# A change to a kernel

A Trainium2 kernel in Tile for eight cores. Each change is traced through the code before it is run; then its result is given, and at the end why.

## The inputs

From the reference program:

~~~python
kernel_name = 'mk_xattn_ffn_d1_seqx_r4_fa5268'
~~~

The reference program's inputs, by name, type and shape, before any split over the cores:

~~~text
x: bfloat16 [16, 512, 256]
ctx_768: bfloat16 [16, 1601, 192]
L0_xattn_Wq: bfloat16 [256, 256]
L0_xattn_Wk: bfloat16 [192, 256]
L0_xattn_Wv: bfloat16 [192, 256]
L0_xattn_Wo: bfloat16 [256, 256]
L0_xattn_bo: bfloat16 [256]
L0_ffn_w_gate: bfloat16 [704, 256]
L0_ffn_w_up: bfloat16 [704, 256]
L0_ffn_w_down: bfloat16 [256, 704]
~~~

## The kernel

This version passes the check below. Lines that stand in the diff are not repeated here, as marked.

~~~python
from concourse import mybir
import concourse.bass as bass
from concourse.masks import make_identity
A = mybir.AluOpType
AF = mybir.ActivationFunctionType
AX = mybir.AxisListType
F32 = mybir.dt.float32
BF = mybir.dt.bfloat16
I32 = mybir.dt.int32
PSUM = bass.MemoryType.PSUM
B = 2
N = 512
M = 1601
NCH = 13
MT = 65
D = 256
C = 192
FF = 704
# ... lines 19 to 52 stand in the diff
        self.ident_f = k.tile([128, 128], F32, name="ident_f")
        self.mhalf = k.tile([128, 4], F32, name="mhalf")
        nc.gpsimd.memset(self.mhalf[:], -0.5)
        make_identity(nc, self.ident_b[:])
        nc.gpsimd.tensor_copy(out=self.ident_f[:], in_=self.ident_b[:])
        self.wz = k.tile([128, 512], BF, name="wz")
        nc.vector.memset(self.wz[:], 0.0)
    def load(self):
        nc, k, ins = self.nc, self.keep, self.ins
        self.xs, self.cs = [], []
        for b in range(B):
            self.xs.append(k.tile([128, 4, D], BF, name=f"xs{b}"))
            self.cs.append(k.tile([128, NCH, C], BF, name=f"cs{b}"))
        self.wq_r = k.tile([128, 2, D], BF, name="wq_r")
        self.wk_r = k.tile([128, 2, D], BF, name="wk_r")
        self.wv = k.tile([128, 2, D], BF, name="wv")
        self.wo = k.tile([128, 2, D], BF, name="wo")
        self.bo = k.tile([128, D], BF, name="bo")
        def ld_x(b, eng):
            eng.dma_start(out=self.xs[b][:], in_=ins["x"][b].rearrange("(t p) d -> p t d", p=128))
        def ld_c(b, eng, eng2):
            src = ins["ctx_768"][b][0:1536].rearrange("(p c) k -> p c k", c=12)
            for i, e in ((0, eng), (1, eng2)):
                e.dma_start(out=self.cs[b][:, 6 * i:6 * i + 6, :], in_=src[:, 6 * i:6 * i + 6, :])
            eng2.dma_start(out=self.cs[b][0:MT, 12, :], in_=ins["ctx_768"][b][1536:M])
        ld_x(0, nc.sync)
        ld_c(0, nc.scalar, nc.sync)
        nc.scalar.dma_start(out=self.wk_r[:, 0, :], in_=ins["L0_xattn_Wk"][0:128])
        nc.scalar.dma_start(out=self.wk_r[64:128, 1, :], in_=ins["L0_xattn_Wk"][128:C])
        nc.sync.dma_start(out=self.wq_r[:], in_=ins["L0_xattn_Wq"][:, :].rearrange("(k p) e -> p k e", p=128))
        nc.scalar.dma_start(out=self.wv[:, 0, :], in_=ins["L0_xattn_Wv"][0:128])
        nc.vector.memset(self.wv[0:64, 1, :], 0.0)
        nc.scalar.dma_start(out=self.wv[64:128, 1, :], in_=ins["L0_xattn_Wv"][128:C])
        ld_x(1, nc.sync)
        ld_c(1, nc.sync, nc.sync)
        nc.sync.dma_start(out=self.wo[:], in_=ins["L0_xattn_Wo"][:, :].rearrange("(k p) e -> p k e", p=128))
        nc.sync.dma_start(out=self.bo[:], in_=ins["L0_xattn_bo"][:].unsqueeze(0).to_broadcast([128, D]))
        self.wg_r = k.tile([128, 6, D], BF, name="wg_r")
        self.wu_r = k.tile([128, 6, D], BF, name="wu_r")
        self.wd_r = k.tile([128, 2, FF], BF, name="wd_r")
        for t, nm in ((self.wg_r, "L0_ffn_w_gate"), (self.wu_r, "L0_ffn_w_up")):
            nc.sync.dma_start(out=t[:, 0:5, :], in_=ins[nm][0:640].rearrange("(i p) k -> p i k", p=128))
            nc.sync.dma_start(out=t[0:64, 5, :], in_=ins[nm][640:FF])
        nc.sync.dma_start(out=self.wd_r[:], in_=ins["L0_ffn_w_down"][:, :].rearrange("(i p) k -> p i k", p=128))
    def pads(self):
        nc, k = self.nc, self.keep
        self.wq = k.tile([128, 2, 16, 32], BF, name="wq")
        self.wk = k.tile([128, 2, 16, 32], BF, name="wk")
        nc.vector.memset(self.wk[:], 0.0)
        nc.vector.memset(self.wq[:], 0.0)
        nc.vector.tensor_copy(out=self.wk[:, 0, :, 0:16], in_=self.wk_r[:, 0, :].rearrange("p (h d) -> p h d", d=16))
        nc.vector.tensor_copy(out=self.wk[64:128, 1, :, 0:16], in_=self.wk_r[64:128, 1, :].rearrange("p (h d) -> p h d", d=16))
        for i in range(2):
            nc.vector.tensor_scalar(out=self.wq[:, i, :, 0:16], in0=self.wq_r[:, i, :].rearrange("p (h d) -> p h d", d=16),
                                    scalar1=0.25, scalar2=None, op0=A.mult)
        self.va = [k.tile([128, NCH, 16, 17], BF, name=f"va{b}") for b in range(B)]
        for b in range(B):
            nc.gpsimd.memset(self.va[b][:, :, :, 16:17], 1.0)
    def ln(self, src, P, T, dst, tag):
        nc, w = self.nc, self.work
        st = w.tile([128, T, 6], F32, name="ln_st" + tag, tag="ln_st" + tag)
# ... lines 114 to 134 stand in the diff
        cT0, cT1 = self.cT[b] = (self.work.tile([128, M], BF, name="cT0", tag="cT0", bufs=1),
                                 self.work.tile([128, M], BF, name="cT1", tag="cT1", bufs=1))
        for part, (dst, w0, pw) in enumerate(((cT0, 0, 128), (cT1, 64, 128))):
            for c0 in range(0, NCH, 8):
                ps = self.ps_m([128, 1024], BF)
# ... lines 140 to 160 stand in the diff
        nc, k = self.nc, self.keep
        cT0, cT1 = self.cT[b]
        xT = self.xT[b]
        qt = self.qT[b][g] = k.tile([128, N], BF, name=f"qT{b}{g}")
# ... lines 165 to 186 stand in the diff
        for c0 in range(0, NCH, 2):
            nc2 = min(2, NCH - c0)
            ps = self.ps_m([128, 512], F32)
# ... lines 190 to 201 stand in the diff
            pairs = [(sg * per + gl, c) for c in range(NCH) for gl in range(per)]
# ... lines 203 to 213 stand in the diff
                g, c = bk["pairs"][q]
                nc.tensor.matmul(s[:, i * 512 + q * W:i * 512 + (q + 1) * W], lhsT=self.kT[bk["b"]][r, g, c * 128:c * 128 + 128],
                                 rhs=self.qT[bk["b"]][g][r, bk["n0"]:bk["n0"] + W], start=True, stop=True)
        return s
    def exp(self, un, s):
        p = self.pp.tile([128, 1536], BF, name="p", tag="p")
        self.nc.scalar.activation(out=p[:, 0:512 * len(un)], in_=s[:, 0:512 * len(un)], func=AF.Exp)
        return p
    def av(self, un, p):
        nc = self.nc
        done = None
        W = un[0]["W"]
        per = 512 // W
        cut = next((i + 1 for i, bk in enumerate(un) if bk["last"] and bk["j"] == 3), len(un))
        for lo, hi in ((0, cut), (cut, len(un))):
            for q in range(per):
                for i in range(lo, hi):
                    bk = un[i]
                    j, b = bk["j"], bk["b"]
                    g, c = bk["pairs"][q]
                    mm = 128 if c < 12 else MT
                    gl = g % per
                    nc.tensor.matmul(self.o[32 * j:32 * j + 17, gl * W:(gl + 1) * W], lhsT=self.va[b][0:mm, c, 4 * g + j, :],
                                     rhs=p[0:mm, i * 512 + q * W:i * 512 + (q + 1) * W], start=bk["first"] and q == 0, stop=c == NCH - 1,
                                     skip_group_check=True)
            if hi > lo and un[hi - 1]["last"] and un[hi - 1]["j"] == 3:
                done = un[hi - 1]
                self.norm_a(done)
        return done
    def norm_a(self, bk):
        bk["os"] = os = self.work.tile([128, 512], F32, name="os", tag="os")
        self.nc.vector.tensor_copy(out=os[:], in_=self.o[:])
    def norm_b(self, bk):
        nc, w, os = self.nc, self.work, bk["os"]
        b, W, sg = bk["b"], bk["W"], bk["sg"]
        ps = self.ps_m([128, 512], F32)
        for t in range(4):
            nc.tensor.transpose(ps[:, t * 128:(t + 1) * 128], os[:, t * 128:(t + 1) * 128], self.ident_f[:])
        v = ps[:].rearrange("p (t h e) -> p t h e", t=4, h=4)
        rc = w.tile([128, 4, 4], F32, name="rc", tag="rc")
        nc.vector.reciprocal(out=rc[:], in_=v[:, :, :, 16])
        nt = W // 128
        per = 512 // W
        for gl in range(per):
            g = sg * per + gl
            t0 = bk["n0"] // 128
            for tl in range(nt):
                i = gl * nt + tl
                nc.vector.tensor_tensor(out=self.on[b][:, t0 + tl, 64 * g:64 * g + 64].rearrange("p (h d) -> p h d", d=16),
                                        in0=v[:, i, :, 0:16], in1=rc[:, i, :].unsqueeze(2).to_broadcast([128, 4, 16]), op=A.mult)
        yield
    def w_quant(self):
# ... lines 266 to 357 stand in the diff
        nc, tc = self.nc, self.tc
        mine, every = self.mine[b][:, t0:t0 + nt, :], self.every.tile([128, 8, nt * D], BF, name=f"every{b}{t0}")
        with tc.collective(replica_groups=[list(range(8))], shared_outs=[every[:]], sems=1) as cc:
            (recv,) = cc.sems
            cc.remote_dma_broadcast_einops(every[:], mine.rearrange("p t d -> p (t d)"), remote_sem=recv, repeat="R p f -> S p R f")
            cc.wait_inc(recv, 16, acquire=[every[:]])
        ov = self.out[:, :, :].rearrange("(r b) (t p) d -> b p r t d", b=B, p=128)[b]
        ev = every[:].rearrange("p r (t d) -> p r t d", t=nt)
        for r in range(8):
            nc.sync.dma_start(out=ov[:, r, t0:t0 + nt], in_=ev[:, r])
    def drain(self, gen):
        for _ in gen:
            pass
    def main(self):
        nc = self.nc
        stream = []
        for b, n0, W in ((0, 0, 512), (1, 0, 256), (1, 256, 128), (1, 384, 128)):
            stream += list(self.phase(b, n0, W))
        units = []
        while stream:
            nb = 2 if len(units) % 2 else 3
            while any(a["W"] != stream[0]["W"] for a in stream[:nb]):
# ... lines 380 to 464 stand in the diff
        tc = self.tc
        with (
            tc.tile_pool(name="keep", bufs=1) as self.keep,
            tc.tile_pool(name="work", bufs=2) as self.work,
            tc.tile_pool(name="pp", bufs=4) as self.pp,
            tc.tile_pool(name="every", bufs=1) as self.every,
            tc.tile_pool(name="pso", bufs=1, space=PSUM) as self.pso,
            tc.tile_pool(name="psm", bufs=2, space=PSUM) as self.psm,
        ):
# ... lines 474 to 479 stand in the diff
                self.nc.vector.memset(self.kT[b][:, :, 1600:NCH * 128], 0.0)
            self.mine = [k.tile([128, 4, D], BF, name=f"mine{b}") for b in range(B)]
            self.on = [k.tile([128, 4, D], BF, name=f"on{b}") for b in range(B)]
            self.o = self.pso.tile([128, 512], F32, name="o")
            self.load()
            self.consts()
            self.nc.vector.memset(self.o[:], 0.0)
            self.pads()
            self.startup = True
            self.tail = False
            with tc.tile_pool(name="pst", bufs=5, space=PSUM) as self.psm_cur:
                for _ in range(10):
                    ps = self.ps_m([128, 512], F32)
                    self.nc.tensor.matmul(ps[:], lhsT=self.wz[:, 0:128], rhs=self.wz[:], start=True, stop=True)
                self.drain(self.ctx_T(0))
                self.drain(self.x_T(0))
                self.drain(self.qk(0, 0))
                self.drain(self.k_tail(0))
                self.v0 = self.vproj(0)
                next(self.v0)
                next(self.v0)
            self.startup = False
            self.psm_cur = self.psm
            with tc.tile_pool(name="pss", bufs=1, space=PSUM, reuse_waits="tile") as self.pss:
                with tc.manual_schedule(engines={mybir.EngineType.PE, mybir.EngineType.Activation}):
                    done = self.main()
            self.tail = True
            with tc.tile_pool(name="pst2", bufs=5, space=PSUM, reuse_waits="tile") as self.psm_cur:
                self.drain(self.norm_b(done))
                self.drain(self.ffn(1, 3))
                self.gather(1, 2, 2)
def kernel(tc, ins, outs):
    Kern(tc, ins, outs).run()
~~~

## The check

Each version is built for the chip and then run in the instruction-level simulator with its race detector on. The run must end, and the outputs must be finite and agree with the reference within bounds. A version can fail by a data race, a semaphore race, a deadlock, NaN or inf, wrong values, a read of memory that it has not written, or a refusal by the build. The simulator fills memory that was never written with NaN and refuses most reads of bytes that still belong to an earlier tile. Tile gives a tile its slot at its first write; tiles of one tag take their slots in the order in which the code first writes them, while other ready work may be reordered; a deadlock over slots is found when the kernel is built.

## Change 1, to the kernel above

~~~diff
--- before.py
+++ after.py
@@ -19,34 +19,76 @@
 def input_shard_spec():
     core = ("core_a", "core_b", "hbm")
     return {"x": (core, None, None), "ctx_768": (core, None, None)}
+def elems(ap):
+    n = 1
+    for s in ap.shape[1:]:
+        n *= s
+    return n
+class Meter:
+    def __init__(self, eng, cost, key, rate):
+        self.eng, self.cost, self.key, self.rate = eng, cost, key, rate
+    def __getattr__(self, name):
+        fn = getattr(self.eng, name)
+        def call(*args, **kw):
+            out = kw.get("out", args[0] if args else None)
+            aps = [a for a in (out, kw.get("in_"), kw.get("in0"), kw.get("in1")) if hasattr(a, "shape")]
+            self.cost[self.key] += self.rate(name, out, aps)
+            return fn(*args, **kw)
+        return call
+def dve_rate(name, out, aps):
+    n = max(elems(a) for a in aps)
+    bf = all(a.dtype == BF for a in aps)
+    if name == "reciprocal":
+        r = 8.3
+    elif name in ("tensor_copy", "tensor_scalar", "memset"):
+        r = 0.3 if bf else 0.6
+    elif name == "tensor_tensor":
+        r = 0.55 if bf else 1.04
+    else:
+        r = 1.04
+    return 0.09 + n * r * 1e-3
+def pool_rate(name, out, aps):
+    return 0.1 + max(elems(a) for a in aps) * 2.1e-3
+def pe_rate(name, out, aps):
+    return elems(out)
 class Kern:
     def __init__(self, tc, ins, outs):
         self.tc, self.nc, self.ins, self.out = tc, tc.nc, ins, outs[0]
-    def quant(self, src, P, F, dst, pre, pool_tt):
-        nc, w = self.nc, self.work
+        self.cost = dict(dve=0.0, pool=0.0, pe=0, m=0)
+        self.V = Meter(tc.nc.vector, self.cost, "dve", dve_rate)
+        self.G = Meter(tc.nc.gpsimd, self.cost, "pool", pool_rate)
+        self.T = Meter(tc.nc.tensor, self.cost, "pe", pe_rate)
+    def quant(self, src, P, F, dst, pre, pool, sfx=""):
+        w, V, G = self.work, self.V, self.G
         nb = F // 16
         blk = lambda ap: ap.rearrange("p (b k) -> p b k", k=16)
         bc = lambda ap: ap.unsqueeze(2).to_broadcast([P, nb, 16])
-        tt = nc.gpsimd.tensor_tensor if pool_tt else nc.vector.tensor_tensor
-        am = w.tile([P, nb], F32, name="q_am", tag="q_am")
-        sc = w.tile([P, nb], F32, name="q_sc", tag="q_sc")
-        r = w.tile([P, nb], F32, name="q_r", tag="q_r")
-        v = w.tile([P, F], F32, name="q_v", tag="q_v")
-        e = w.tile([P, F], I32, name="q_e", tag="q_e", bufs=1)
-        m = w.tile([P, F], BF, name="q_m", tag="q_m")
-        t = w.tile([P, F], BF, name="q_t", tag="q_t")
-        q = w.tile([P, F], BF, name="q_q", tag="q_q")
-        nc.vector.tensor_reduce(out=am[:], in_=blk(src), axis=AX.X, op=A.max, apply_absolute_value=True)
-        nc.vector.tensor_scalar(out=sc[:], in0=am[:], scalar1=pre / 6.0, scalar2=1e-12, op0=A.mult, op1=A.max)
-        nc.vector.reciprocal(out=r[:], in_=sc[:])
-        nc.vector.tensor_scalar(out=r[:], in0=r[:], scalar1=pre * (1.0 - 2.0 ** -20), scalar2=None, op0=A.mult)
-        tt(out=blk(v[:]), in0=blk(src), in1=bc(r[:]), op=A.mult)
-        nc.vector.tensor_scalar(out=e[:], in0=v[:].bitcast(I32), scalar1=0x7F800000, scalar2=None, op0=A.bitwise_and)
-        nc.vector.tensor_scalar(out=m[:], in0=e[:].bitcast(F32), scalar1=1.0, scalar2=96.0, op0=A.max, op1=A.mult)
-        tt(out=t[:], in0=v[:], in1=m[:], op=A.add)
-        nc.vector.tensor_tensor(out=q[:], in0=t[:], in1=m[:], op=A.subtract)
-        tt = nc.gpsimd.tensor_tensor if pool_tt is True else nc.vector.tensor_tensor
-        tt(out=blk(dst), in0=blk(q[:]), in1=bc(sc[:]), op=A.mult)
+        am = w.tile([P, nb], F32, name="q_am", tag="q_am" + sfx, bufs=1 if sfx else 2)
+        sc = w.tile([P, nb], F32, name="q_sc", tag="q_sc" + sfx, bufs=1 if sfx else 2)
+        r = w.tile([P, nb], F32, name="q_r", tag="q_r" + sfx, bufs=1 if sfx else 2)
+        v = w.tile([P, F], F32, name="q_v", tag="q_v" + sfx, bufs=1 if sfx else 2)
+        e = w.tile([P, F], I32, name="q_e", tag="q_e" + sfx, bufs=1)
+        m = w.tile([P, F], BF, name="q_m", tag="q_m" + sfx, bufs=1 if sfx else 2)
+        t = w.tile([P, F], BF, name="q_t", tag="q_t" + sfx, bufs=1 if sfx else 2)
+        q = w.tile([P, F], BF, name="q_q", tag="q_q" + sfx, bufs=1 if sfx else 2)
+        V.tensor_reduce(out=am[:], in_=blk(src), axis=AX.X, op=A.max, apply_absolute_value=True)
+        V.tensor_scalar(out=sc[:], in0=am[:], scalar1=pre / 6.0, scalar2=1e-12, op0=A.mult, op1=A.max)
+        V.reciprocal(out=r[:], in_=sc[:])
+        V.tensor_scalar(out=r[:], in0=r[:], scalar1=pre * (1.0 - 2.0 ** -20), scalar2=None, op0=A.mult)
+        yield
+        (G if pool > 0 else V).tensor_tensor(out=blk(v[:]), in0=blk(src), in1=bc(r[:]), op=A.mult)
+        if pool > 0:
+            yield
+        V.tensor_scalar(out=e[:], in0=v[:].bitcast(I32), scalar1=0x7F800000, scalar2=None, op0=A.bitwise_and)
+        V.tensor_scalar(out=m[:], in0=e[:].bitcast(F32), scalar1=1.0, scalar2=96.0, op0=A.max, op1=A.mult)
+        yield
+        (G if pool > 1 else V).tensor_tensor(out=t[:], in0=v[:], in1=m[:], op=A.add)
+        if pool > 1:
+            yield
+        V.tensor_tensor(out=q[:], in0=t[:], in1=m[:], op=A.subtract)
+        if pool > 2:
+            yield
+        (G if pool > 2 else V).tensor_tensor(out=blk(dst), in0=blk(q[:]), in1=bc(sc[:]), op=A.mult)
     def consts(self):
         nc, k = self.nc, self.keep
         self.ident_b = k.tile([128, 128], BF, name="ident_b")
@@ -114,21 +156,24 @@
         mv = w.tile([128, T, 2], F32, name="ln_mv" + tag, tag="ln_mv" + tag)
         rs = w.tile([128, T], F32, name="ln_rs" + tag, tag="ln_rs" + tag)
         for t in range(T):
-            nc.vector.bn_stats(out=st[:, t, :], in_=src(t))
+            self.V.bn_stats(out=st[:, t, :], in_=src(t))
         for t in range(T):
-            nc.vector.bn_aggr(out=mv[:, t, :], in_=st[:, t, :])
-        nc.vector.tensor_scalar(out=rs[:], in0=mv[:, :, 1], scalar1=1e-5, scalar2=None, op0=A.add)
-        nc.gpsimd.tensor_tensor(out=rs[:], in0=rs[:], in1=self.mhalf[:, 0:T], op=A.pow)
+            self.V.bn_aggr(out=mv[:, t, :], in_=st[:, t, :])
+        self.V.tensor_scalar(out=rs[:], in0=mv[:, :, 1], scalar1=1e-5, scalar2=None, op0=A.add)
+        yield
+        self.G.tensor_tensor(out=rs[:], in0=rs[:], in1=self.mhalf[:, 0:T], op=A.pow)
+        yield
         for t in range(T):
-            nc.vector.tensor_scalar(out=dst(t), in0=src(t), scalar1=mv[:, t, 0:1], scalar2=rs[:, t:t + 1],
+            self.V.tensor_scalar(out=dst(t), in0=src(t), scalar1=mv[:, t, 0:1], scalar2=rs[:, t:t + 1],
                                     op0=A.subtract, op1=A.mult)
     def evict(self, out, in_):
         self.ev += 1
         if self.ev % 2 and self.startup:
             self.nc.scalar.copy(out=out, in_=in_)
         else:
-            self.nc.vector.tensor_copy(out=out, in_=in_)
+            self.V.tensor_copy(out=out, in_=in_)
     def ps_m(self, shape, dt):
+        self.cost["m"] += 1
         return self.psm_cur.tile(shape, dt, name="pm", tag="m")
     def ctx_T(self, b):
         nc, k = self.nc, self.keep
@@ -140,21 +185,22 @@
                 tot = 0
                 for c in range(c0, min(NCH, c0 + 8)):
                     mm = 128 if c < 12 else MT
-                    nc.tensor.transpose(ps[0:pw, (c - c0) * 128:(c - c0) * 128 + mm], self.cs[b][0:mm, c, w0:w0 + pw],
+                    self.T.transpose(ps[0:pw, (c - c0) * 128:(c - c0) * 128 + mm], self.cs[b][0:mm, c, w0:w0 + pw],
                                         self.ident_b[0:mm, 0:mm])
                     tot += mm
                 self.evict(dst[0:pw, c0 * 128:c0 * 128 + tot], ps[0:pw, 0:tot])
-                yield
+                yield "go"
+        yield
     def x_T(self, b):
         nc, w = self.nc, self.work
         xn = w.tile([128, 4, D], BF, name="xn", tag="xn", bufs=1)
         self.xT[b] = w.tile([128, 2, N], BF, name="xT", tag="xT", bufs=1)
-        self.ln(lambda t: self.xs[b][:, t, :], 128, 4, lambda t: xn[:, t, :], "1")
+        yield from self.ln(lambda t: self.xs[b][:, t, :], 128, 4, lambda t: xn[:, t, :], "1")
         yield
         ps = self.ps_m([128, 1024], BF)
         for kk in range(2):
             for t in range(4):
-                nc.tensor.transpose(ps[:, kk * 512 + t * 128:kk * 512 + (t + 1) * 128], xn[:, t, kk * 128:(kk + 1) * 128], self.ident_b[:])
+                self.T.transpose(ps[:, kk * 512 + t * 128:kk * 512 + (t + 1) * 128], xn[:, t, kk * 128:(kk + 1) * 128], self.ident_b[:])
         self.evict(self.xT[b][:].rearrange("p k n -> p (k n)"), ps[:])
         yield
     def qk(self, b, g):
@@ -165,22 +211,24 @@
         for m0 in range(0, 1536, 512):
             ps = self.ps_m([128, 512], F32)
             for i, ct in enumerate((cT0, cT1)):
-                nc.tensor.matmul(ps[:], lhsT=self.wk[:, i, 4 * g:4 * g + 4, :], rhs=ct[:, m0:m0 + 512], start=i == 0, stop=i == 1)
+                self.T.matmul(ps[:], lhsT=self.wk[:, i, 4 * g:4 * g + 4, :], rhs=ct[:, m0:m0 + 512], start=i == 0, stop=i == 1)
             self.evict(self.kT[b][:, g, m0:m0 + 512], ps[:])
-            yield
+            yield "go"
         ps = self.ps_m([128, N], F32)
         for kk in range(2):
-            nc.tensor.matmul(ps[:], lhsT=self.wq[:, kk, 4 * g:4 * g + 4, :], rhs=xT[:, kk, :], start=kk == 0, stop=kk == 1)
+            self.T.matmul(ps[:], lhsT=self.wq[:, kk, 4 * g:4 * g + 4, :], rhs=xT[:, kk, :], start=kk == 0, stop=kk == 1)
         self.evict(qt[:], ps[:])
-        yield
+        self.ready.add(("q", b, g))
+        yield "go"
     def k_tail(self, b):
         nc = self.nc
         ps = self.ps_m([128, 512], F32)
         for g in range(4):
             for i, ct in enumerate(self.cT[b]):
-                nc.tensor.matmul(ps[:, g * MT:(g + 1) * MT], lhsT=self.wk[:, i, 4 * g:4 * g + 4, :], rhs=ct[:, 1536:M], start=i == 0, stop=i == 1)
+                self.T.matmul(ps[:, g * MT:(g + 1) * MT], lhsT=self.wk[:, i, 4 * g:4 * g + 4, :], rhs=ct[:, 1536:M], start=i == 0, stop=i == 1)
+        self.ready.add(("k", b))
         self.evict(self.kT[b][:, :, 1536:M], ps[:, 0:4 * MT].rearrange("p (g m) -> p g m", g=4))
-        yield
+        yield "go"
     def vproj(self, b):
         nc = self.nc
         cT0, cT1 = self.cT[b]
@@ -190,12 +238,13 @@
             for c in range(c0, c0 + nc2):
                 mm = 128 if c < 12 else MT
                 o = (c - c0) * D
-                nc.tensor.matmul(ps[0:mm, o:o + D], lhsT=cT0[:, c * 128:c * 128 + mm], rhs=self.wv[:, 0, :], start=True, stop=False)
-                nc.tensor.matmul(ps[0:mm, o:o + D], lhsT=cT1[:, c * 128:c * 128 + mm], rhs=self.wv[:, 1, :], start=False, stop=True)
+                self.T.matmul(ps[0:mm, o:o + D], lhsT=cT0[:, c * 128:c * 128 + mm], rhs=self.wv[:, 0, :], start=True, stop=False)
+                self.T.matmul(ps[0:mm, o:o + D], lhsT=cT1[:, c * 128:c * 128 + mm], rhs=self.wv[:, 1, :], start=False, stop=True)
             mm = 128 if c0 < 12 else MT
             self.evict(self.va[b][0:mm, c0:c0 + nc2, :, 0:16].rearrange("p c h d -> p (c h) d"),
                        ps[0:mm, 0:D * nc2].rearrange("p (h d) -> p h d", d=16))
-            yield
+            self.ready.update(("v", b, c) for c in range(c0, c0 + nc2))
+            yield "go"
     def phase(self, b, n0, W):
         per = 512 // W
         for sg in range(4 // per):
@@ -203,11 +252,13 @@
             for i in range(NCH):
                 for j in range(4):
                     yield dict(b=b, n0=n0, W=W, j=j, pairs=pairs[i * per:(i + 1) * per], first=i == 0, last=i == NCH - 1, sg=sg)
-    def scores(self, un, u):
+    def scores(self, un, u, warm=0):
         nc = self.nc
         nb = 3 - u % 2
         s = self.pss.tile([128, 512 * nb], F32, name=f"s{nb}", tag=f"s{nb}")
         W = un[0]["W"]
+        for _ in range(warm):
+            nc.tensor.matmul(s[:, 0:512], lhsT=self.wz[:, 0:128], rhs=self.wz[:], start=True, stop=True)
         for q in range(512 // W):
             for i, bk in enumerate(un):
                 r = slice(32 * bk["j"], 32 * bk["j"] + 32)
@@ -266,92 +317,100 @@
         for src in (self.wg_r, self.wu_r):
             for i0, ni, P in ((0, 2, 128), (2, 2, 128), (4, 1, 128), (5, 1, 64)):
                 ap = src[0:P, i0:i0 + ni, :].rearrange("p i k -> p (i k)")
-                self.quant(ap, P, ni * D, ap, 1.0, True)
+                yield from self.quant(ap, P, ni * D, ap, 1.0, 3, "w")
                 yield
         for i in range(2):
-            self.quant(self.wd_r[:, i, :], 128, FF, self.wd_r[:, i, :], 1.0, True)
-            yield
+            for f0 in (0, 352):
+                ap = self.wd_r[:, i, f0:f0 + 352]
+                yield from self.quant(ap, 128, 352, ap, 1.0, 3, "w")
+                yield
+        self.wq_done = True
     def w_T(self):
         nc, k = self.nc, self.keep
         self.wgT = k.tile([128, 2, FF], BF, name="wgT")
         self.wuT = k.tile([128, 2, FF], BF, name="wuT")
         self.wdT = k.tile([128, 6, D], BF, name="wdT")
-        nc.gpsimd.memset(self.wdT[64:128, 5, :], 0.0)
-        self.drain(self.wq_gen)
+        self.G.memset(self.wdT[64:128, 5, :], 0.0)
+        while not self.wq_done:
+            yield "wait"
         for src, dst in ((self.wg_r, self.wgT), (self.wu_r, self.wuT)):
             for kk in range(2):
                 ps = self.ps_m([128, 1024], BF)
                 for i in range(6):
                     P = 128 if i < 5 else 64
-                    nc.tensor.transpose(ps[:, i * 128:i * 128 + P], src[0:P, i, kk * 128:(kk + 1) * 128], self.ident_b[0:P, 0:P])
-                nc.vector.tensor_copy(out=dst[:, kk, :], in_=ps[:, 0:FF])
-                yield
+                    self.T.transpose(ps[:, i * 128:i * 128 + P], src[0:P, i, kk * 128:(kk + 1) * 128], self.ident_b[0:P, 0:P])
+                self.V.tensor_copy(out=dst[:, kk, :], in_=ps[:, 0:FF])
+                yield "go"
         for c0, nch in ((0, 4), (4, 2)):
             ps = self.ps_m([128, 1024], BF)
             for c in range(c0, c0 + nch):
                 P = 128 if c < 5 else 64
                 for i in range(2):
-                    nc.tensor.transpose(ps[0:P, (c - c0) * 256 + i * 128:(c - c0) * 256 + i * 128 + 128],
+                    self.T.transpose(ps[0:P, (c - c0) * 256 + i * 128:(c - c0) * 256 + i * 128 + 128],
                                         self.wd_r[:, i, c * 128:c * 128 + P], self.ident_b[:])
             nf = 4 if c0 == 0 else 1
-            nc.vector.tensor_copy(out=self.wdT[:, c0:c0 + nf, :].rearrange("p c d -> p (c d)"), in_=ps[:, 0:256 * nf])
+            self.V.tensor_copy(out=self.wdT[:, c0:c0 + nf, :].rearrange("p c d -> p (c d)"), in_=ps[:, 0:256 * nf])
             if c0:
-                nc.vector.tensor_copy(out=self.wdT[0:64, 5, :], in_=ps[0:64, 256:512])
-            yield
+                self.V.tensor_copy(out=self.wdT[0:64, 5, :], in_=ps[0:64, 256:512])
+            yield "go"
+        yield
+        self.wt_done = True
     def ffn(self, b, t):
         nc, w = self.nc, self.work
         psb = self.ps_m([128, 1024], BF)
         for kk in range(2):
-            nc.tensor.transpose(psb[:, kk * 128:(kk + 1) * 128], self.on[b][:, t, kk * 128:(kk + 1) * 128], self.ident_b[:])
+            self.T.transpose(psb[:, kk * 128:(kk + 1) * 128], self.on[b][:, t, kk * 128:(kk + 1) * 128], self.ident_b[:])
         oT = w.tile([128, 2, 128], BF, name="oT", tag="oT")
-        nc.vector.tensor_copy(out=oT[:].rearrange("p k n -> p (k n)"), in_=psb[:, 0:256])
+        self.V.tensor_copy(out=oT[:].rearrange("p k n -> p (k n)"), in_=psb[:, 0:256])
         xb = w.tile([128, D], F32, name="xb", tag="xb")
-        nc.gpsimd.tensor_tensor(out=xb[:], in0=self.xs[b][:, t, :], in1=self.bo[:], op=A.add)
+        self.G.tensor_tensor(out=xb[:], in0=self.xs[b][:, t, :], in1=self.bo[:], op=A.add)
         yield
         ps = self.ps_m([128, 512], F32)
         for kk in range(2):
-            nc.tensor.matmul(ps[:, 0:D], lhsT=oT[:, kk, :], rhs=self.wo[:, kk, :], start=kk == 0, stop=kk == 1)
+            self.T.matmul(ps[:, 0:D], lhsT=oT[:, kk, :], rhs=self.wo[:, kk, :], start=kk == 0, stop=kk == 1)
         x1 = w.tile([128, D], F32, name="x1", tag="x1")
-        nc.vector.tensor_tensor(out=x1[:], in0=ps[:, 0:D], in1=xb[:], op=A.add)
+        self.V.tensor_tensor(out=x1[:], in0=ps[:, 0:D], in1=xb[:], op=A.add)
         h0 = w.tile([128, D], F32, name="h0", tag="h0")
-        self.ln(lambda _: x1[:], 128, 1, lambda _: h0[:], "2")
+        yield from self.ln(lambda _: x1[:], 128, 1, lambda _: h0[:], "2")
         hq = w.tile([128, D], BF, name="hq", tag="hq")
-        self.quant(h0[:], 128, D, hq[:], 1.0, 0)
+        yield from self.quant(h0[:], 128, D, hq[:], 1.0, 0)
         yield
         psb = self.ps_m([128, 1024], BF)
         for kk in range(2):
-            nc.tensor.transpose(psb[:, kk * 128:(kk + 1) * 128], hq[:, kk * 128:(kk + 1) * 128], self.ident_b[:])
+            self.T.transpose(psb[:, kk * 128:(kk + 1) * 128], hq[:, kk * 128:(kk + 1) * 128], self.ident_b[:])
         hT = w.tile([128, 2, 128], BF, name="hT", tag="hT")
-        nc.vector.tensor_copy(out=hT[:].rearrange("p k n -> p (k n)"), in_=psb[:, 0:256])
-        yield
+        self.V.tensor_copy(out=hT[:].rearrange("p k n -> p (k n)"), in_=psb[:, 0:256])
+        yield
+        while not self.wt_done:
+            yield "wait"
         h2 = w.tile([128, FF], F32, name="h2", tag="h2")
         for f0 in range(0, FF, 256):
             fw = min(256, FF - f0)
             ps = self.ps_m([128, 512], F32)
             for o0, wT in ((0, self.wgT), (256, self.wuT)):
                 for kk in range(2):
-                    nc.tensor.matmul(ps[:, o0:o0 + fw], lhsT=hT[:, kk, :], rhs=wT[:, kk, f0:f0 + fw], start=kk == 0, stop=kk == 1)
+                    self.T.matmul(ps[:, o0:o0 + fw], lhsT=hT[:, kk, :], rhs=wT[:, kk, f0:f0 + fw], start=kk == 0, stop=kk == 1)
             yield "hold"
             th = w.tile([128, 256], F32, name="th", tag="th")
             nc.scalar.activation(out=th[:, 0:fw], in_=ps[:, 0:fw], func=AF.Tanh, scale=0.5)
             w1 = w.tile([128, 256], F32, name="w1", tag="w1")
-            nc.vector.scalar_tensor_tensor(out=w1[:, 0:fw], in0=th[:, 0:fw], scalar=1.0, in1=ps[:, 0:fw], op0=A.add, op1=A.mult)
-            nc.vector.tensor_tensor(out=h2[:, f0:f0 + fw], in0=w1[:, 0:fw], in1=ps[:, 256:256 + fw], op=A.mult)
+            self.V.scalar_tensor_tensor(out=w1[:, 0:fw], in0=th[:, 0:fw], scalar=1.0, in1=ps[:, 0:fw], op0=A.add, op1=A.mult)
+            self.V.tensor_tensor(out=h2[:, f0:f0 + fw], in0=w1[:, 0:fw], in1=ps[:, 256:256 + fw], op=A.mult)
             yield
         gq = w.tile([128, 768], BF, name="gq", tag="gq")
-        nc.gpsimd.memset(gq[:, FF:768], 0.0)
-        self.quant(h2[:], 128, FF, gq[:, 0:FF], 0.5, 0 if self.tail else 2)
+        self.G.memset(gq[:, FF:768], 0.0)
+        yield from self.quant(h2[:], 128, FF, gq[:, 0:FF], 0.5, 0 if self.tail else 2)
         yield
         psb = self.ps_m([128, 1024], BF)
         gT = w.tile([128, 6, 128], BF, name="gT", tag="gT")
         for i in range(6):
-            nc.tensor.transpose(psb[:, i * 128:(i + 1) * 128], gq[:, i * 128:(i + 1) * 128], self.ident_b[:])
-        nc.vector.tensor_copy(out=gT[:].rearrange("p i n -> p (i n)"), in_=psb[:, 0:768])
+            self.T.transpose(psb[:, i * 128:(i + 1) * 128], gq[:, i * 128:(i + 1) * 128], self.ident_b[:])
+        self.V.tensor_copy(out=gT[:].rearrange("p i n -> p (i n)"), in_=psb[:, 0:768])
         yield
         ps = self.ps_m([128, 512], F32)
         for i in range(6):
-            nc.tensor.matmul(ps[:, 0:D], lhsT=gT[:, i, :], rhs=self.wdT[:, i, :], start=i == 0, stop=i == 5)
-        nc.vector.tensor_tensor(out=self.mine[b][:, t, :], in0=ps[:, 0:D], in1=x1[:], op=A.add)
+            self.T.matmul(ps[:, 0:D], lhsT=gT[:, i, :], rhs=self.wdT[:, i, :], start=i == 0, stop=i == 5)
+        self.V.tensor_tensor(out=self.mine[b][:, t, :], in0=ps[:, 0:D], in1=x1[:], op=A.add)
         self.ready.add((b, t))
         yield
     def gather(self, b, t0, nt):
@@ -380,85 +439,142 @@
                 nb -= 1
             units.append(stream[:nb])
             stream = stream[nb:]
-        queue = []
-        state = dict(hold=None, active=[])
+        class Job:
+            def __init__(self, gen):
+                self.gen, self.ready, self.big = gen, 0.0, gen.__name__ == "ffn"
         def chain(*gens):
             for g in gens:
                 yield from g
-        def step():
-            while len(state["active"]) < 2 and queue:
-                state["active"].append(queue.pop(0))
-            if not state["active"]:
-                return "idle"
-            g = state["active"].pop(0)
+        queue, active, held = [], [], []
+        clk = dict(now=0.0, dve=0.0, pool=0.0, mi=0, cols=0)
+        mfree = [0.0, 0.0]
+        cost = self.cost
+        def put(*gens):
+            queue.extend(Job(g) for g in gens)
+        def advance(job):
+            cost.update(dve=0.0, pool=0.0, pe=0, m=0)
             try:
-                r = next(g)
+                r = next(job.gen)
             except StopIteration:
-                return step()
-            if r == "hold":
-                state["hold"] = g
-                return "hold"
-            state["active"].append(g)
+                r = "end"
+            t = clk["now"]
+            if cost["dve"]:
+                t = max(t, clk["dve"])
+            if cost["pool"]:
+                t = max(t, clk["pool"])
+            t += cost["dve"] + cost["pool"]
+            if cost["dve"]:
+                clk["dve"] = t
+            if cost["pool"]:
+                clk["pool"] = t
+            job.ready = t + (0.6 if cost["dve"] or cost["pool"] else 0.0)
+            for _ in range(cost["m"]):
+                mfree[clk["mi"] % 2] = job.ready
+                clk["mi"] += 1
+            clk["cols"] += cost["pe"]
+            return r
+        def step(limit):
+            while queue and (not queue[0].big or sum(j.big for j in active) < 2):
+                active.append(queue.pop(0))
+            for job in list(active):
+                if job in held or job.ready > clk["now"] or mfree[clk["mi"] % 2] > clk["now"]:
+                    continue
+                if clk["dve"] > clk["now"] + limit:
+                    return False
+                active.remove(job)
+                r = advance(job)
+                if r == "hold":
+                    held.append(job)
+                    mfree[(clk["mi"] - 1) % 2] = 1e9
+                    job.mi = (clk["mi"] - 1) % 2
+                if r == "go":
+                    job.ready = 0.0
+                if r != "end":
+                    active.append(job)
+                if r != "wait":
+                    return True
+            return False
         def post():
-            g = state["hold"]
-            if g is not None:
-                state["hold"] = None
-                next(g)
-                state["active"].insert(0, g)
-        queue.append(chain(self.v0, *[self.qk(0, g) for g in range(1, 4)], self.x_T(1), self.ctx_T(1),
-                           self.qk(1, 0), self.k_tail(1), *[self.qk(1, g) for g in range(1, 4)], self.vproj(1), self.w_T()))
-        wq = self.wq_gen = self.w_quant()
+            for job in held[:1]:
+                held.remove(job)
+                advance(job)
+                clk["now"] += 0.27
+                mfree[job.mi] = job.ready
+        def need(un, av):
+            for bk in un:
+                for g, c in bk["pairs"]:
+                    keys = [("v", bk["b"], c)] if av else [("q", bk["b"], g), ("k", bk["b"])]
+                    while any(k not in self.ready for k in keys):
+                        late.append(clk["now"])
+                        advance(first)
+        def scores(u, warm=0):
+            need(units[u], False)
+            return self.scores(units[u], u, warm)
+        late = []
+        put(chain(self.v0, *[self.qk(0, g) for g in range(1, 4)], self.x_T(1), self.ctx_T(1),
+                  self.qk(1, 0), self.k_tail(1), *[self.qk(1, g) for g in range(1, 4)], self.vproj(1), self.w_T()))
+        first = queue[0]
+        put(self.w_quant())
         nu = len(units)
-        ss = {0: self.scores(units[0], 0), 1: self.scores(units[1], 1)}
+        ss = {0: scores(0), 1: scores(1)}
         ps = {}
+        norms = []
         def av(u):
+            need(units[u], True)
             done = self.av(units[u], ps.pop(u))
-            if done is None:
-                return None
-            if u == nu - 1:
-                return done
-            state["norm"] = done
+            if done is not None:
+                clk["dve"] = max(clk["dve"], clk["now"]) + 0.6
+                if u < nu - 1:
+                    norms.append(done)
+            return done
         def norm():
-            done = state.pop("norm", None)
-            if done is None:
+            if not norms:
                 return False
+            done = norms.pop()
             self.drain(self.norm_b(done))
+            clk["dve"] = max(clk["dve"], clk["now"]) + 1.5
+            mfree[clk["mi"] % 2] = clk["dve"]
+            clk["mi"] += 1
+            clk["cols"] += 1024
             if done["b"] == 0 and done["sg"] == 3:
-                queue.extend([self.ffn(0, t) for t in range(4)])
-                queue.append(self.gath_gen(0, 0, 4))
+                put(*[self.ffn(0, t) for t in range(4)])
+                put(self.gath_gen(0, 0, 4))
             if done["b"] == 1 and done["n0"] == 0 and done["sg"] == 1:
-                queue.extend([self.ffn(1, 0), self.ffn(1, 1), self.gath_gen(1, 0, 2)])
+                put(self.ffn(1, 0), self.ffn(1, 1), self.gath_gen(1, 0, 2))
             if done["n0"] == 256:
-                queue.append(self.ffn(1, 2))
+                put(self.ffn(1, 2))
             return True
         for u in range(0, nu, 2):
+            clk["now"] += 0.05 + 0.43 * len(units[u])
             ps[u] = self.exp(units[u], ss.pop(u))
             if u + 2 < nu:
-                ss[u + 2] = self.scores(units[u + 2], u + 2)
+                ss[u + 2] = scores(u + 2)
             if u:
                 av(u - 1)
             last = av(u)
             post()
             if u + 1 < nu:
+                clk["now"] += 0.05 + 0.43 * len(units[u + 1])
                 ps[u + 1] = self.exp(units[u + 1], ss.pop(u + 1))
             if u + 3 < nu:
-                ss[u + 3] = self.scores(units[u + 3], u + 3)
-            if not norm():
-                if step() != "hold":
-                    step()
-            elif state["hold"] is None:
-                step()
-            if u % 4 == 2:
-                next(wq, None)
+                ss[u + 3] = scores(u + 3, warm=int(clk["cols"] < 700))
+            clk["cols"] = 0
+            near = any(bk["last"] and bk["j"] == 3 for x in units[u + 1:u + 4] for bk in x)
+            norm()
+            for _ in range(4):
+                if clk["cols"] > 1300 or not step(0.0 if near else 1.2):
+                    break
         if last is None:
             last = av(nu - 1)
-        while state["active"] or queue or state["hold"]:
+        while active or queue:
+            clk["now"] += 1.0
             post()
-            step()
+            step(1.0)
+        print('late', len(late), late[:5], late[-5:], 'now', clk['now'])
         return last
     def gath_gen(self, b, t0, nt):
         while any((b, t) not in self.ready for t in range(t0, t0 + nt)):
-            yield
+            yield "wait"
         self.gather(b, t0, nt)
         yield
     def run(self):
@@ -474,6 +590,7 @@
             k = self.keep
             self.ev = 0
             self.ready = set()
+            self.wq_done = self.wt_done = False
             self.qT, self.cT, self.xT = [{}, {}], {}, {}
             self.kT = [k.tile([128, 4, NCH * 128], BF, name=f"kT{b}") for b in range(B)]
             for b in range(B):
~~~

### Trace

1. The hunks in order.
 - `Meter` wraps the vector, gpsimd and tensor engines for cost counting.
 - `quant` becomes a generator with a tag suffix; `"w"` tags have `bufs=1`.
 - `ln` becomes a generator, and `evict` and `ps_m` are metered.
 - `ctx_T`, `qk`, `k_tail` and `vproj` get `"go"` yields, the last three also `ready` keys; `x_T` gets `yield from self.ln`.
 - `scores` gets `warm` matmuls into `s[:, 0:512]`.
 - `w_quant` splits `wd_r` into two 352-column halves and sets `wq_done`.
 - `w_T` waits for `wq_done` and sets `wt_done`; `ffn` waits for `wt_done`.
 - `main` gets jobs, a modelled clock, `need`, `held`, `norms` and up to 4 steps per trip.
 - `gath_gen` yields `"wait"`; `run` initialises the flags.

2. `Meter`: does forwarding change an operand? `call` ends in `return fn(*args, **kw)`, unchanged. `out` is `kw.get("out", args[0])`, which covers the positional `memset`, `transpose` and `matmul`. Every V call passes out and inputs by name, so `max(...)` is never empty. Nothing on the chip changes.

3. `quant` and `ln` as generators: is any caller left that would create one and never run it? `x_T` and `ffn` use `yield from self.ln`; `w_quant` and `ffn` use `yield from self.quant`. No bare call is left. Engine choice: `pool=3` puts the three multiply/add/multiply ops on GpSimd as `True` did; `pool=2` puts two there, as before; 0 puts none. All operands are in SBUF, which GpSimd may access. A 352-column half gives 22 blocks of 16, and the 352 boundary falls on a block edge, so the scales are the same.

4. SBUF bytes per partition.
 - keep: xs 4096, cs 9984, four weights 4096, bo 512, wg_r/wu_r 6144, wd_r 2816, wq/wk 4096, va 14144, constants 1824, kT 26624, qT 8192, wgT/wuT/wdT 8704, mine/on 8192. Sum 99424.
 - work before: cT 6464, xn/xT 4096, os/rc 4224, ln 512, q_am/sc/r 1152, q_v 5632, q_e 2816, q_m/t/q 8448, oT/hq/hT 3072, xb/x1/h0 6144, h2 5632, th/w1 4096, gq/gT 6144. Sum 58432.
 - new `"w"` tags: 384 + 2048 + 2048 + 3072 = 7552, giving 65984.
 - pp 12288; every 16384 + 8192 + 8192 = 32768.
 The total is 210464. The Trainium skill (SBUF) gives about 208 KiB usable, 212992 bytes. It fits with about 2.5 KB left.

5. Slots of interleaved jobs. `not queue[0].big or sum(...) < 2` keeps at most two `ffn` jobs active; a held job is appended back to `active`, so it counts. Each job has at most one live tile per tag among `x1`, `h0`, `h2`, `gq`, `hT`, `q_v`, `q_sc`, and these have two slots. `q_e` has one slot, but its write and its read by `m` are in one segment with no yield between. The `"w"` tags have one user, whose quants follow one another. In code order the live count never exceeds the slots, so no cycle starts here.

6. PSUM tag `m`, two slots, PE and Activation in code order. Can a held tile block PE before its tanh is in the stream? `yield "hold"` leaves tile n live, and `mfree[(mi-1)%2] = 1e9`. Step then allows one more tile, n+1 (perhaps also held), and at n+2 sees 1e9 and stops. Next trip: `post()` releases `held[:1]`, the older one, then `norm()` takes n+2, which is that freed slot; n+3 stays blocked until the second tanh. Every step segment takes at most one `m` tile, and the segment resumed by `post` takes none.

7. `need` advances `first` without looking at `mfree`. With two held tiles, such an allocation would make PE wait for a held tile's tanh. Can both exist? A hold needs `wt_done`, which is set after the final `yield` of `w_T`, the last member of `first`. So no tile is held while `first` still has work. That wait is unreachable.

8. Keys: startup drains `qk(0,0)` and `k_tail(0)`, and the two `next(self.v0)` set v keys for chunks 0 to 3 before their yields. `self.ready = set()` stands before `load`. `scores(0)` finds `("q",0,0)` and `("k",0)`. Unit 21 covers blocks 52 onward, so group 1 needs `("q",0,1)`; `need` issues it first if absent. For b=1, the keys arrive before the chain enters `w_T`, so `while any(...)` ends. `("k", b)` is added before its evict, but in the same segment. `cT` and `xT` have one slot each; batch 1 writes them after all batch 0 readers in the chain.

9. Warm matmul: bank 0 of `s` is first written with K=128, then by the 32-row tile of block 0. The Trainium skill (PSUM) warns about different row tiles of one tiling mode in one bank. The full-height matmul uses every row group, including block 0's, so it is not a separate concurrent row tile. It has `start=True, stop=True`, `wz` is memset at startup, and the real matmuls with `start=True` rewrite all 512 columns before exp.

10. Last unit: `av` now returns `done` for any unit. Blocks 208, 104 and 104 give 83, 42 and 42 units, so nu = 167, last index 166. That is even, and `last = av(166)` is the final `done`. Every earlier assignment is overwritten. No unit loses its norm: at most one end falls in a trip.

11. Termination: `w_quant` sets `wq_done`, the chain ends with `wt_done`, and the `ffn` jobs pass their wait. Gather (0,0,4) waits for keys `(0,t)`, added at the end of each `ffn`. The final loop adds 1.0 to `now` each trip and posts holds, so no 1e9 persists. The tail drains `ffn(1,3)` with both flags true.

12. w_T reads quantized `wg_r`, `wu_r` and `wd_r` only after `wq_done`, so all quant writes precede the transposes in code and are tracked.

13. Weighing: no fault stands. The riskiest access is a third `m` tile beside held `ffn` tiles; it is closed by `mfree[(clk["mi"] - 1) % 2] = 1e9` together with `while not self.wt_done`. The SBUF margin of about 2.5 KB is the second risk. The forecast is a pass.

Verdict before the run: it passes the check (chance of passing: 82 in 100).

### Result

The version passed the check.

## Why change 1 passed

A near version read memory that it had not written, or went out of bounds:

~~~text
concourse.bass_interp.WorkerFailure: Worker process crashed during simulation: 1 (exit code 1), 2 (exit code 1), 3 (exit code 1), 4 (exit code 1), 5 (exit code 1), 6 (exit code 1), 7 (exit code 1), 8 (exit code 1)
Worker 1 raised RuntimeError: Attempt to read data for sbuf tensor va1_175 (id: 31) accessed memory that's partially uninitialized
(The other workers' errors are in this exception's `raised`, and on stderr.)
~~~

From that version to this one (the hunks that bear on the fault; 9 others are left out):

~~~diff
--- before.py
+++ after.py
@@ -241,5 +244,6 @@
             self.evict(self.va[b][0:mm, c0:c0 + nc2, :, 0:16].rearrange("p c h d -> p (c h) d"),
                        ps[0:mm, 0:D * nc2].rearrange("p (h d) -> p h d", d=16))
-            yield
+            self.ready.update(("v", b, c) for c in range(c0, c0 + nc2))
+            yield "go"
     def phase(self, b, n0, W):
         per = 512 // W
@@ -494,12 +501,25 @@
                 clk["now"] += 0.27
                 mfree[job.mi] = job.ready
+        def need(un, av):
+            for bk in un:
+                for g, c in bk["pairs"]:
+                    keys = [("v", bk["b"], c)] if av else [("q", bk["b"], g), ("k", bk["b"])]
+                    while any(k not in self.ready for k in keys):
+                        late.append(clk["now"])
+                        advance(first)
+        def scores(u, warm=0):
+            need(units[u], False)
+            return self.scores(units[u], u, warm)
+        late = []
         put(chain(self.v0, *[self.qk(0, g) for g in range(1, 4)], self.x_T(1), self.ctx_T(1),
                   self.qk(1, 0), self.k_tail(1), *[self.qk(1, g) for g in range(1, 4)], self.vproj(1), self.w_T()))
+        first = queue[0]
         put(self.w_quant())
         nu = len(units)
-        ss = {0: self.scores(units[0], 0), 1: self.scores(units[1], 1)}
+        ss = {0: scores(0), 1: scores(1)}
         ps = {}
         norms = []
         def av(u):
+            need(units[u], True)
             done = self.av(units[u], ps.pop(u))
             if done is not None:
~~~

Change 1 lets a modelled clock decide how far the projection chain has advanced when attention is issued: `step` skips a job when `job.ready > clk["now"]` or its `m` slot is modelled busy. The place that could most easily break is batch 1. `av` reads `self.va[b][0:mm, c, 4 * g + j, :]`, whose columns 0:16 are written only by the evict in `vproj`. If the clock holds the chain back, that read comes first in code order, and Tile can track no write that has not been issued.

`need(units[u], True)` at the head of `av(u)` closes this. It calls `advance(first)`, ignoring the clock, until each `("v", b, c)` is present. `vproj` adds the key only after the evict call. `scores(u)` does the same for the `q` and `k` keys.

The near version had neither `need` nor the `v` keys, and its message names `va1`, "partially uninitialized". That fits a tile whose column 16 was set to 1.0 by `pads` while columns 0:16 of some chunk were unwritten. The message does not name the reader, but in the printed code only the matmul in `av` reads `va`, so it is an `av` matmul of batch 1. The `"go"` yields also speed the chain up, but only `need` guarantees the order. The deciding rule, write before first read in issue order, comes from the code and the message.

The trace in hindsight. Step 8 decided it: `need` issues missing producers before their readers, and the keys for batch 1 end the loop. It has one false detail: "Unit 21 covers blocks 52 onward". Units alternate 3 and 2 blocks, so unit 20 covers blocks 50, 51 and 52, and unit 21 covers 53 and 54; group 1 is first needed at unit 20. `need` handles that unit alike.

The SBUF sum recounts to 210464 bytes and the unit count to 167. The pass settles the doubts about space and about an `m` slot cycle in the build. Step 13 ranked those two first, while the near version's run shows the read of `va` to be the exposed place. Whether the warm matmul is safe on the chip is not run.

To carry over. When a change lets a modelled clock or budget pace the jobs that produce tiles, check that each consumer forces its own producers to be issued first, or itself waits for their ready key or flag, whatever the clock says, and that the ready key is added only after the write is issued, or at least in the same segment with no yield between, as in `k_tail`.
